# A change to a kernel

A Trainium2 kernel in raw Bass. Each change is traced through the code before it is run; then its result is given, and at the end why.

## The inputs

The reference program's inputs, by name, type and shape:

~~~text
x: float32 [16, 112, 256]
ctx_1024: float32 [16, 375, 256]
mask_Bx1xS2_ik1: int32 [16, 1, 375]
L0_xattn_Wq: float32 [256, 256]
L0_xattn_bq: float32 [256]
L0_xattn_Wk: float32 [256, 256]
L0_xattn_bk: float32 [256]
L0_xattn_Wv: float32 [256, 256]
L0_xattn_bv: float32 [256]
L0_xattn_Wo: float32 [256, 256]
L0_xattn_bo: float32 [256]
L0_xattn_g0: float32 [256]
L0_xattn_beta0: float32 [256]
L0_ffn_gate_w: float32 [256, 8]
L0_ffn_gate_b: float32 [8]
L0_ffn_rw1: float32 [8, 256, 512]
L0_ffn_rb1: float32 [8, 512]
L0_ffn_rw2: float32 [8, 256, 512]
L0_ffn_rb2: float32 [8, 512]
L0_ffn_rw3: float32 [8, 512, 256]
L0_ffn_rb3: float32 [8, 256]
L0_ffn_sw1: float32 [2, 256, 512]
L0_ffn_sb1: float32 [2, 512]
L0_ffn_sw2: float32 [2, 256, 512]
L0_ffn_sb2: float32 [2, 512]
L0_ffn_sw3: float32 [2, 512, 256]
L0_ffn_sb3: float32 [2, 256]
L1_xattn_Wq: float32 [256, 256]
L1_xattn_Wk: float32 [256, 256]
L1_xattn_Wv: float32 [256, 256]
L1_xattn_Wo: float32 [256, 256]
L1_ffn_W: float32 [256, 256]
L1_ffn_b: float32 [256]
L1_ffn_V_r: float32 [256, 32]
L1_ffn_C: float32 [256, 32]
~~~

## The kernel

This version passes the check below. Parts that the changes do not touch are left out, as marked.

~~~python
from contextlib import ExitStack
import concourse.bass as bass
from concourse import mybir
F32 = mybir.dt.float32
BF16 = mybir.dt.bfloat16
I32 = mybir.dt.int32
ALU = mybir.AluOpType
AX_X = mybir.AxisListType.X
ACT = mybir.ActivationFunctionType
P = 128
B, S, D = 16, 112, 256
K = 375
# ... lines 13 to 15 left out
C = D // P
G = 4
NG = B // G
GS = G * S
E, SE, H = 8, 2, 512
HM = H // P
NH, HD = 16, 16
NT_E = B * S // P
REGION = B * S + P
ROWS = E * REGION + E * P
DONE = tuple((2 * (i + 1) * GS + E * (P - 1)) // P for i in range(NG))
NTILE = DONE[-1]
SEG = NG * E
# ... lines 29 to 39 left out
def wait_alone(eng, always, semaphore, value):
    value = eng.to_reg(value)
    eng.wait_ge(always, 1)
    eng.wait_ge(semaphore, value)
def first_layer(nc, ctx, stages, then, dram, x_res, xh_moe, weight1, weight2, slots, expert_row, row_base, weights, mhalf, ps, bank, ident, ones, tiles_ready, scattered, new_semaphore, pool_semaphore, block):
    def sb(name, shape, dt=F32):
        return ctx.enter_context(nc.sbuf_tensor(name, shape, dt))
    def sem(name):
        return new_semaphore(name)
    rw1, rw2, rw3 = weights
    (ctxT, ctxn, mask_i, drop, keep, sc, scm, probs, pT, uT, qT, xhT, xh), (wk1, wv1, cT, ka, kr, va), (sw1, sw2, sw3, gluT) = stages
    add = drop
# ... lines 52 to 82 left out
    before = sb("before", [S, S])
# ... lines 84 to 109 left out
    first = sb("first", [S, SEG + 1])
# ... lines 111 to 132 left out
    s.update({n: pool_semaphore(n) for n in ("mask_in0", "mask_in1")})
# ... lines 134 to 142 left out
    experts, second = then(s)
    @block.sync
    def _(sp):
# ... lines 146 to 149 left out
        def load_context(i, j):
            b = i * G + j
            sp.dma_start(ctxT[:, j, :, :], dram["ctx_t"][b].rearrange("(c p) k -> p c k", p=P)).then_inc(s[f"ctx_in{j}"], 16)
            for rows in (slice(0, S), slice(S, KC)):
                sp.dma_start(ctxn[rows, j, :, :], dram["ctx"][b].rearrange("(c p) d -> p c d", p=KC)[rows]).then_inc(s[f"ctx_in{j}"], 16)
# ... lines 155 to 178 left out
        for dst, name in ((g0_b, "g0"), (beta_b, "beta0")):
            sp.dma_start(dst[:], dram[name].rearrange("(o n) -> o n", o=1).to_broadcast([S, D])).then_inc(s["small_in"], 16)
# ... lines 181 to 183 left out
        sp.dma_start(sb3_b[:], dram["sb3"].rearrange("(o e) n -> o e n", o=1).to_broadcast([S, SE, D])).then_inc(s["small_in"], 16)
# ... lines 185 to 191 left out
        for dst, name in ((before, "before"), (iota, "iota"), (lower, "lower"), (steps, "steps"), (tiles, "tiles"), (region, "region"), (partition, "partition")):
            sp.dma_start(dst[:], dram[name]).then_inc(s["route_in"], 16)
        sp.wait_ge(s["zeros_ready"], 1)
        sp.dma_start(dram["xg"][E * REGION:ROWS, :].rearrange("(t p) d -> p t d", p=P),
                     zeros[:].unsqueeze(1).to_broadcast([P, E, D])).then_inc(s["idle_rows"], 16)
# ... lines 197 to 208 left out
        def load_weights(dst, name, sign):
            for e in range(E):
                sp.dma_start(dst[:, e, :, :], dram[name][e].rearrange("(c p) n -> p c n", p=P)).then_inc(s[sign], 16)
# ... lines 212 to 224 left out
    def _(pool):
        n = Count()
        def load_mask(b):
            pool.dma_start(mask_i[:, b % 2, :], dram["mask"][b].to_broadcast([S, K])).then_inc(s[f"mask_in{b % 2}"], 16)
# ... lines 229 to 245 left out
        def add_bias(i):
            pool.wait_ge(s["sb3_ready"], 2)
            pool.wait_ge(s["xh1_ready"], (i + 1) * G)
            pool.tensor_tensor(x_res[:, i * G:(i + 1) * G, :], x_res[:, i * G:(i + 1) * G, :],
                               sb3_b[:, 0, :].unsqueeze(1).to_broadcast([S, G, D]), ALU.add).then_inc(s["sb3_added"], 1)
# ... lines 251 to 264 left out
        def scatter(i, batches=range(G)):
            pool.wait_ge(s["slots_ready"], i + 1)
            for b in (i * G + j for j in batches):
                for k in range(2):
                    pool.indirect_dma_start(out=dram["xg"], out_offset=bass.IndirectOffsetOnAxis(ap=places[0:S, k, b:b + 1], axis=0),
                                            in_=xh_moe[:, b, :], in_offset=None).then_inc(scattered, 16)
# ... lines 271 to 293 left out
        for e in range(E):
            if e % 2 == 0:
                pool.wait_ge(s["p12_ps"], (NG - 1) * U + G + e // 2 + 1)
            pool.indirect_dma_start(out=dram["xg"], out_offset=bass.IndirectOffsetOnAxis(ap=pads[:, e:e + 1], axis=0),
                                    in_=zeros[:], in_offset=None).then_inc(scattered, 16)
# ... lines 299 to 301 left out
    def _(v):
        V, done = nc.vector, s["dve"]
# ... lines 304 to 314 left out
        def normalized(what, i, dst, sign):
            v.wait_ge(s["mv_ready"], NORMS[what, i] + 1)
            v.wait_ge(s["rstd_ready"], NORMS[what, i] + 1)
            for j in range(G):
                V.tensor_scalar(dst(j), x_res[:, i * G + j, :], mv[:, j, 0:1], rstd[:, j:j + 1],
                                ALU.subtract, ALU.mult).then_inc(sign, 1)
# ... lines 321 to 366 left out
        def scaled(i, at):
            v.wait_ge(s["rstd_ready"], NORMS["a", i] + 1)
            for j in range(G):
                v.wait_ge(done, at - (G - 1 - j))
                V.scalar_tensor_tensor(o_sb[:, j, :], o_sb[:, j, :], rstd[:, j:j + 1], beta_b[:], ALU.mult, ALU.add).then_inc(done, 1)
                n()
        def added(i, at):
            for j in range(G):
                v.wait_ge(done, at - (G - 1 - j))
# ... lines 376 to 382 left out
        def glu(i, m):
# ... lines 384 to 386 left out
            V.scalar_tensor_tensor(gluT[:, m, :], bank[up_in(i, m)[1]][:, 0:GS], sb12[:, 1, m:m + 1], silu[:, m % 2, :],
                                   ALU.add, ALU.mult).then_inc(s["glu_ready"], 1)
# ... lines 389 to 393 left out
        def keys(b):
# ... lines 395 to 397 left out
            V.tensor_tensor(kr[:], ps[:, 2:4, 0:KP], ka[:, b % 2, 0, :, :], ALU.subtract).then_inc(s["k_read"], 1)
# ... lines 399 to 469 left out
        def tiles_counted():
            V.memset(upto[:, 0, :], 0.0).then_inc(done, 1)
            v.wait_ge(done, n())
            V.tensor_tensor(over[:], counts[:].rearrange("p g e -> p (g e)").unsqueeze(2).to_broadcast([S, SEG, NT_E]),
                            steps[:].unsqueeze(1).to_broadcast([S, SEG, NT_E]), ALU.is_gt).then_inc(done, 1)
# ... lines 475 to 481 left out
            V.tensor_tensor(prod[:], lower[:].unsqueeze(1).to_broadcast([S, NG, E, E]),
                            ntile[:].unsqueeze(2).to_broadcast([S, NG, E, E]), ALU.mult).then_inc(done, 1)
# ... lines 484 to 486 left out
            V.tensor_tensor(first[:, 0:SEG].rearrange("p (g e) -> p g e", e=E), before_e[:],
                            before_g[:, 0:NG].unsqueeze(2).to_broadcast([S, NG, E]), ALU.add).then_inc(done, 1)
            V.tensor_copy(first[:, SEG:], before_g[:, NG:]).then_inc(done, 1)
            n()
            n()
        def segments_begun():
            v.wait_ge(done, n.now())
            V.tensor_tensor(started[:], tiles[:].unsqueeze(2).to_broadcast([S, NTILE, SEG]),
                            first[:, 1:].unsqueeze(1).to_broadcast([S, NTILE, SEG]), ALU.is_ge).then_inc(done, 1)
# ... lines 496 to 498 left out
        def experts_of_tiles():
# ... lines 500 to 507 left out
            V.tensor_scalar(at_first[:, SEG:], first[:, SEG:], -float(P), float(E * REGION), ALU.mult, ALU.add).then_inc(done, 1)
            n(2)
            v.wait_ge(done, n())
            V.tensor_copy(expert_row[:], expert_f[0:1, :]).then_inc(tiles_ready, 1)
            V.tensor_tensor(jump[:], at_first[:, 1:], at_first[:, 0:SEG], ALU.subtract).then_inc(done, 1)
            n()
        def rows_of_tiles():
            v.wait_ge(done, n.now())
            V.tensor_tensor(started[:], started[:], jump[:].unsqueeze(1).to_broadcast([S, NTILE, SEG]), ALU.mult).then_inc(done, 1)
# ... lines 517 to 519 left out
        def moves_of_tiles():
# ... lines 521 to 523 left out
            V.tensor_copy(row_base[:], base_f[0:1, :]).then_inc(tiles_ready, 1)
            V.scalar_tensor_tensor(shift[:], tiles[:], float(P), base_f[:], ALU.mult, ALU.subtract).then_inc(done, 1)
            n()
        def tiles_behind(k):
            v.wait_ge(done, n.now())
            V.tensor_tensor(behind, slot_f[:, k, :].unsqueeze(2).to_broadcast([S, B, NTILE]),
                            base_f[:].unsqueeze(1).to_broadcast([S, B, NTILE]), ALU.subtract).then_inc(done, 1)
# ... lines 531 to 581 left out
        at = n.now()
        scaled(0, at)
        at = n.now()
# ... lines 585 to 587 left out
        for i in range(1, NG):
# ... lines 589 to 624 left out
            at = n.now()
            glu(i - 1, 6)
            scaled(i, at)
            at = n.now()
# ... lines 629 to 680 left out
    def _(a):
        A = nc.scalar.activation
# ... lines 683 to 686 left out
        a.dma_start(ident[:], dram["identity"]).then_inc(s["ident_in"], 16)
        def turned_over(what, i, dst):
            for c in range(C):
                a.wait_ge(s["T_ps"], TURNS[what, i] * C + (c + 1))
                A(dst[:, c, :], bank[6 + c][:, 0:GS], ACT.Copy).then_inc(s["T_ready"], 1)
        def queries(i):
            for m in range(C):
                a.wait_ge(s["q_ps"], i * C + (m + 1))
                A(qT[:, m, :], bank[4 + m][:, 0:GS], ACT.Identity, bias=bqk[:, m:m + 1]).then_inc(s["q_ready"], 1)
        def gates_in_rows(i):
            a.wait_ge(s["lr_ps"], i + 1)
            A(lg_row[:], bank[6][0:E, 0:GS], ACT.Identity, bias=gb[:, 0:1]).then_inc(s["lr_ready"], 1)
        def exps(b):
            j = b % G
            a.wait_ge(s["max_ready"], b + 1)
            A(probs[:, b % 2, :], scm[:, b % 2, :], ACT.Exp, bias=nmx[:, j:j + 1], accum_out=rsum[:, j:j + 1]).then_inc(s["p_ready"], 1)
        def p_out(b):
# ... lines 704 to 706 left out
            A(pT[:, b % 2, :], bank[6][0:KC, 0:NKC * S], ACT.Copy).then_inc(s["pT_ready"], 1)
        def silus(i, m):
            a.wait_ge(s["p12_ps"], i * U + (m + 1))
            if i or m >= 2:
                a.wait_ge(s["glu_ready"], i * U + (m - 1))
            A(silu[:, m % 2, :], bank[up_in(i, m)[0]][:, 0:GS], ACT.Silu, bias=sb12[:, 0, m:m + 1]).then_inc(s["silu_ready"], 1)
        def keys(b):
# ... lines 714 to 716 left out
            A(ka[:, b % 2, 0, :, :], ps[:, 2:4, 0:KP], ACT.Copy).then_inc(s["k1_ready"], 1)
        def values(b):
# ... lines 719 to 723 left out
            A(va[0:KC, b % 2, 2, :, 0:HD], bank[hi][0:KC, 0:D].rearrange("p (h d) -> p h d", d=HD), ACT.Copy).then_inc(s["v_ready"], 1)
# ... lines 725 to 745 left out
        def gates_up(i):
            a.wait_ge(s["sub_ready"], i + 1)
            A(gates[:], gates[:], ACT.Exp).then_inc(s["exp_ready"], 1)
# ... lines 749 to 800 left out
    def _(t):
        mm = nc.tensor.matmul
# ... lines 803 to 844 left out
        def gates_over(i):
            t.wait_ge(s["lr_ready"], i + 1)
            for j in range(G):
                last = nc.tensor.transpose(bank[7][0:S, j * E:(j + 1) * E], lg_row[0:E, j * S:(j + 1) * S], ident[0:E, 0:E])
            last.then_inc(s["l_ps"], 1)
        def p_T(b):
            t.wait_ge(s["p_ready"], b + 1)
            t.wait_ge(s["pT_ready"], b)
            for k in range(NKC):
                last = nc.tensor.transpose(bank[6][0:KC, k * S:(k + 1) * S], probs[:, b % 2, k * KC:(k + 1) * KC], ident[0:S, 0:S])
            last.then_inc(s["pT_ps"], 1)
        def u(b):
# ... lines 857 to 859 left out
            for m in range(C):
                for k in range(NKC):
                    last = mm(bank[7][:, m * S:(m + 1) * S], ctxn[:, j, k, m * P:(m + 1) * P], pT[:, b % 2, k * S:(k + 1) * S],
                              start=k == 0, stop=k == NKC - 1)
            last.then_inc(s["u_ps"], 1)
        def o(b):
            t.wait_ge(s["uT_ready"], b + 1)
            for c in range(C):
                last = mm(bank[7][0:S, D:2 * D], uT[:, b % 2, c * S:(c + 1) * S], wvo[:, c, :], start=c == 0, stop=c == C - 1)
            last.then_inc(s["o_ps"], 1)
        def up(i, m):
            if m == 0:
                t.wait_ge(s["shared_in"], 48)
                t.wait_ge(s["sh_read"], i * G)
                if i == 0:
                    t.wait_ge(s["v_ready"], G)
            elif i < NG - 1:
                t.wait_ge(s["glu_ready"], i * U + m)
            elif m > 1:
                t.wait_ge(s["glu_ready"], i * U + (m - 1))
            e, h = divmod(m, HM)
            for k, w in enumerate((sw1, sw2)):
                for c in range(C):
                    last = mm(bank[up_in(i, m)[k]][:, 0:GS], w[:, e, c, h * P:(h + 1) * P], x1T[:, c, :], start=c == 0, stop=c == C - 1)
            last.then_inc(s["p12_ps"], 1)
        def down(i, j):
            b = i * G + j
            if j < 2:
                t.wait_ge(s["glu_ready"], i * U + U)
            else:
                t.wait_ge(s["sh_read"], b - 1)
            for m in range(U):
                e, h = divmod(m, HM)
                last = mm(bank[j % 2][0:S, 0:D], gluT[:, m, j * S:(j + 1) * S], sw3[:, e, h, :], start=m == 0, stop=m == U - 1)
            last.then_inc(s["sh_ps"], 1)
        def keys(b):
# ... lines 896 to 899 left out
            for m in range(C):
                for c in range(C):
                    last = mm(ps[:, 2 + m, 0:KP], wk1[:, c, m * P:(m + 1) * P], cT[:, b % 3, c, :], start=c == 0, stop=c == C - 1)
            last.then_inc(s["k_ps"], 1)
        def values(b):
# ... lines 905 to 908 left out
            for k in range(NKC):
                for c in range(C):
                    last = mm(bank[values_in(b)[k // 2]][0:KC, (k % 2) * D:(k % 2 + 1) * D], cT[:, b % 3, c, k * KC:(k + 1) * KC],
                              wv1[:, c, :], start=c == 0, stop=c == C - 1)
            last.then_inc(s["v_ps"], 1)
        def positions(i):
            t.wait_ge(s["both_ready"], i + 1)
            row = both[:].rearrange("p b e -> p (b e)")
            mm(bank[6][0:S, 0:GE], before[:], row, start=True, stop=True)
            mm(bank[6][:, GE:2 * GE], ones[0:S, :], row, start=True, stop=True).then_inc(s["pos_ps"], 1)
        t.wait_ge(s["qk_in"], 16 * 2)
        for c in range(C):
            for k in range(C):
                mm(bank[c][:, 0:D], wq_t[:, k, c * P:(c + 1) * P], wk_t[:, k, :], start=k == 0, stop=k == C - 1)
        t.wait_ge(s["fold_in"], 16 * 4)
        for c in range(C):
            for k in range(C):
                mm(bank[2 + c][:, 0:D], wv_t[:, k, c * P:(c + 1) * P], wo[:, k, :], start=k == 0, stop=k == C - 1)
        for c in range(C):
            for k in range(C):
                mm(bank[4][:, c:c + 1], wk_t[:, k, c * P:(c + 1) * P], cols[:, 0, k:k + 1], start=k == 0, stop=k == C - 1)
        for c in range(C):
            for k in range(C):
                mm(bank[4][:, C + c:C + c + 1], wq_t[:, k, c * P:(c + 1) * P], cols[:, 1, k:k + 1], start=k == 0, stop=k == C - 1)
        t.wait_ge(s["rep_ready"], 2 * C)
        for k in range(C):
            mm(bank[5][0:S, D:D + 1], rep[:, 0, k, :], cols[:, 1, k:k + 1], start=k == 0, stop=k == C - 1)
        for k in range(C):
            mm(bank[5][0:S, 0:D], rep[:, 1, k, :], wo[:, k, :], start=k == 0, stop=False)
        mm(bank[5][0:S, 0:D], ones[0:1, 0:S], bo_row[:], start=False, stop=True).then_inc(s["fold_ps"], 1)
# ... lines 939 to 969 left out
        for i in range(1, NG):
# ... lines 971 to 989 left out
            up(i - 1, 0)
            u(b + 1)
            up(i - 1, 1)
            p_T(b + 2)
            o(b + 1)
            up(i - 1, 2)
            u(b + 2)
            up(i - 1, 3)
            p_T(b + 3)
            o(b + 2)
            up(i - 1, 4)
# ... lines 1001 to 1003 left out
            up(i - 1, 5)
            o(b + 3)
            up(i - 1, 6)
# ... lines 1007 to 1010 left out
            up(i - 1, 7)
            if i > 1 and b < NV:
                values(b)
            down(i - 1, 0)
            if i + 1 < NG:
                keys(b + 1)
                down(i - 1, 1)
                values(b + 1)
                down(i - 1, 2)
# ... lines 1020 to 1024 left out
                down(i - 1, 3)
# ... lines 1026 to 1036 left out
        down(i - 1, 1)
        positions(i)
        down(i - 1, 2)
        keys(14)
        down(i - 1, 3)
        up(i, 0)
        keys(15)
        for m in range(1, U):
            up(i, m)
        for j in range(G):
            down(i, j)
        t.wait_ge(s["sh_read"], B)
        t.wait_ge(s["k_read"], B)
        t.wait_ge(s["v_ready"], NV)
        t.wait_ge(s["slots_ready"], NG)
# ... lines 1052 to 1065 stand in the diff
    def sync(sp):
        sp.wait_ge(tiles_ready, 2)
        sp.wait_ge(scattered, 16 * (2 * B + E))
        for n in range(NTILE):
            q = n % 2
            at = sp.value_load(row_base[0:1, n:n + 1], min_val=0, max_val=ROWS - P)
            if n >= 2:
                sp.wait_ge(s["rT_ps"], n - 1)
            sp.dma_start(rows[:, q, :], xg[bass.ds(at, P), :]).then_inc(s[f"rows_in{q}"], 16)
# ... lines 1075 to 1081 stand in the diff
        def load_bias(n):
            e = pool.value_load(expert_row[0:1, n:n + 1], min_val=0, max_val=E - 1)
            pool.dma_start(rb3[:, n % 2, :], dram["rb3"][bass.ds(e, 1), :].to_broadcast([P, D])).then_inc(s[f"rb3_in{n % 2}"], 16)
        def store(n):
            pool.wait_ge(s["y_ready"], n + 1)
            pool.dma_start(yscr[n * P:(n + 1) * P, :], y[:, n % 2, :]).then_inc(s[f"y_out{n % 2}"], 16)
        load_bias(0)
        load_bias(1)
        for n in range(NTILE):
            store(n)
            if n + 2 < NTILE:
                load_bias(n + 2)
# ... lines 1094 to 1106 stand in the diff
        def back(n):
            q = n % 2
            if n >= 2:
                v.wait_ge(s[f"y_out{q}"], n // 2 * 16)
            v.wait_ge(s[f"rb3_in{q}"], (n // 2 + 1) * 16)
            v.wait_ge(s["y_ps"], n + 1)
            V.tensor_tensor(y[:, q, :], bank[6][:, 0:D], rb3[:, q, :], ALU.add).then_inc(s["y_ready"], 1)
        front(0)
        for n in range(NTILE):
            if n + 1 < NTILE:
                front(n + 1)
            back(n)
            beside(n + 1)
    def scalar(a, beside):
        A = nc.scalar.activation
# ... lines 1122 to 1143 stand in the diff
            q = n % 2
            t.wait_ge(s[f"rows_in{q}"], (n // 2 + 1) * 16)
            if n:
                t.wait_ge(s["rT_ready"], n)
            for c in range(C):
                last = nc.tensor.transpose(bank[0][:, c * P:(c + 1) * P], rows[:, q, c * P:(c + 1) * P], ident[:])
# ... lines 1150 to 1192 stand in the diff
    DEPTH = 3 * 2 * HD
    QUAD = 4
    yscr, kscr, vscr, qscr = (dram[n] for n in ("yscr", "kscr", "vscr", "qscr"))
    ((cT_1, cT_2, kst_1, vt, qst_1, kst_2, kst_3, va, pT, outT, heads, xhL, mxh, mr, mparts, mT, rec),
     (wq1, wo1, wf, vrT, cfT, bf_b, identb, stat, mv, rstd, yg, xh, xhT, qa, qr, kst_0, qst_0, wv1, cT_0)) = tensors
    kst, qst, cT = (kst_0, kst_1, kst_2, kst_3), (qst_0, qst_1), (cT_1, cT_0, cT_2)
    s = {n: new_semaphore("d_" + n) for n in (
        "weights_in", "wf_ps", "wf_ready", "identb_ready", "below_ready", "scaled", "added", "mixed", "xh_ready",
        "q_ps", "q1_ready", "q2_ready", "q3_ready", "q_out", "qs_in0", "qs_in1",
        "k_in0", "k_in1", "k_in2", "k_in3", "v_in0", "v_in1", "s_ps", "s_max", "m_ready", "mT_ps", "mT_ready", "clear", "ones_ready",
        "mrow_in0", "mrow_in1", "st_ps", "p_ready", "pv_ps", "outT_ready", "out_ps", "heads_ready", "o_ps", "x3_ready", "bf_added",
        "f_ps", "fl_ps", "bl_added", "res_ready", "res_out")}
    s.update({n: pool_semaphore("d_" + n) for n in ("y_in0", "y_in1", "y_in2", "y_in3")})
    s.update({n: first[n] for n in ("mv_ready", "rstd_ready", "T_ps", "T_ready", "dve", "pool", "cT_in0", "cT_in1", "cT_in2", "wv1_in",
# ... lines 1207 to 1217 left out
    AHEAD, LAST = slice(0, G - 1), slice(G - 1, G)
    TAIL = TN + 10 * C
    def pair_uses():
        for b in range(B - 1):
            what, i = blocks_in(b)
            ahead = [("score", b + 2, g) for g in range(8)] if b + 2 < B else [None] * 8
            uses = ahead[0:2] + [("out", b - 1) if b else None] + ahead[2:4] + [("over", what, i) if what else None]
            uses += ahead[4:7] + [("product", what, i) if what else None] + ahead[7:8]
            yield from (use for use in uses if use is not None)
    PAIR = {("score", b, g): g % 2 for b in range(2) for g in range(8)}
    PAIR.update({use: n % 2 for n, use in enumerate(pair_uses())})
# ... lines 1229 to 1252 left out
    def mT_at(b):
        at = ps[0:3 * NH, 7, GS:GS + S // 2] if b else ps[0:3 * NH, 0, 0:S // 2]
        return at.bitcast(BF16)
# ... lines 1256 to 1290 left out
    def sync(sp):
# ... lines 1292 to 1303 left out
        sp.wait_ge(routed["p2_ps"], NTILE)
# ... lines 1305 to 1321 left out
    def add_bias(pool, i):
        pool.wait_ge(s["xh_ready"], (NORMS["f", i] + 1) * G)
        pool.wait_ge(s["weights_in"], 16 * 6)
        at = x_res[:, i * G:(i + 1) * G, :]
        nc.gpsimd.tensor_tensor(at, at, bf_b[:].unsqueeze(1).to_broadcast([S, G, D]), ALU.add).then_inc(s["bf_added"], 1)
    def rstd_of(pool, n, norm, js=slice(0, G)):
# ... lines 1328 to 1331 left out
    def gather(pool, i, j):
        b = i * G + j
        for q in range(2):
            pool.wait_ge(routed[f"y_out{q}"], (DONE[i] + 1 - q) // 2 * 16)
        if i:
            pool.wait_ge(s["mixed"], 2 * (b - G + 1))
        for k in range(2):
            pool.indirect_dma_start(out=yg[:, j, k, :], out_offset=None, in_=yscr[0:DONE[i] * P, :],
                                    in_offset=bass.IndirectOffsetOnAxis(ap=slots[0:S, k, b:b + 1], axis=0)).then_inc(s[f"y_in{j}"], 16)
# ... lines 1341 to 1355 left out
    def gpsimd(pool, n):
# ... lines 1357 to 1384 left out
        rstd_of(pool, n, NORMS["f", i] + 1, LAST)
    def mean_var(v, n, i, js=slice(0, G)):
# ... lines 1387 to 1408 left out
    def vector_beside(v, n, m):
        if m == 13:
            v.tensor_copy(identb[:], ident[:]).then_inc(s["identb_ready"], 1)
# ... lines 1412 to 1422 left out
    def vector(v, n):
        V, done = nc.vector, s["dve"]
        def maximum(b, g):
            v.wait_ge(s["s_ps"], b * 8 + (g + 1))
            p = 2 * PAIR["score", b, g]
            V.tensor_reduce(mxh[:, 2 * g:2 * g + 2], ps[0:S, p:p + 2, 0:K], axis=AX_X, op=ALU.max).then_inc(s["s_max"], 1)
# ... lines 1429 to 1445 left out
        def finish(b):
            v.wait_ge(s["out_ps"], b + 1)
            out_ps = out_bank(b)[0:S, :].rearrange("p (h d) -> p h d", d=32)
            V.reciprocal(rec[:].unsqueeze(2), out_ps[:, :, HD:HD + 1]).then_inc(s["heads_ready"], 1)
            v.wait_ge(s["heads_ready"], b * 2 + 1)
            V.tensor_tensor(heads[:, b, :].rearrange("p (h d) -> p h d", d=HD), out_ps[:, :, 0:HD],
                            rec[:].unsqueeze(2).to_broadcast([S, NH, HD]), ALU.mult).then_inc(s["heads_ready"], 1)
# ... lines 1453 to 1456 left out
        def attended(i, js=slice(0, G)):
            for j in range(js.start, js.stop):
                at, count = part_of("o", i, j)
                v.wait_ge(s["o_ps"], i * G + count)
                V.tensor_tensor(x_res[:, i * G + j, :], at, x_res[:, i * G + j, :], ALU.add).then_inc(s["x3_ready"], 1)
        def bias_added(js):
            v.wait_ge(s["xh_ready"], NORMS["f", NG - 1] * G + js.stop)
            v.wait_ge(s["weights_in"], 16 * 6)
            at = x_res[:, (NG - 1) * G + js.start:(NG - 1) * G + js.stop, :]
            V.tensor_tensor(at, at, bf_b[:].unsqueeze(1).to_broadcast([S, js.stop - js.start, D]), ALU.add).then_inc(s["bl_added"], 1)
        def results(i, js=slice(0, G)):
            if i < NG - 1:
                v.wait_ge(s["bf_added"], i + 1)
            else:
                v.wait_ge(s["bl_added"], 1 + (js == LAST))
            for j in range(js.start, js.stop):
                at, count = part_of("f", i, j)
# ... lines 1474 to 1477 left out
                V.tensor_tensor(x_res[:, i * G + j, :], at, x_res[:, i * G + j, :], ALU.add).then_inc(s["res_ready"], 1)
# ... lines 1479 to 1529 left out
        v.wait_ge(s["x3_ready"], i * G + LAST.stop)
# ... lines 1531 to 1537 left out
    def query_out(a, i, m, at):
# ... lines 1539 to 1541 left out
        nc.scalar.activation(qr[:, m, :], at[:, 0:GS], ACT.Copy, scale=0.25).then_inc(s["q1_ready"], 1)
    def chunk_out(a, what, i, c, at):
        a.wait_ge(s["T_ps"], TN + TURNS[what, i] * C + (c + 1))
        nc.scalar.activation(xhT[:, c, :], at[:, 0:GS], ACT.Copy).then_inc(s["T_ready"], 1)
# ... lines 1546 to 1554 left out
    def scalar_beside(a, m):
        if m == 3:
            a.wait_ge(first["sh_read"], B)
# ... lines 1558 to 1560 left out
        if 3 <= m < 6:
            dst, name = ((vrT, "vr_t"), (cfT, "cf_t"), (wf, "wf_t"))[m - 3]
            a.dma_start(dst[:], dram[name].rearrange("(c p) n -> p c n", p=P) if dst is wf else dram[name]).then_inc(s["weights_in"], 16)
        elif 6 <= m < 8:
            dst, name = ((wq1, "wq1_t"), (wo1, "wo1_t"))[m - 6]
            a.dma_start(dst[:], dram[name].rearrange("(c p) n -> p c n", p=P)).then_inc(s["weights_in"], 16)
        elif m == 8:
            a.dma_start(bf_b[:], dram["bf"].rearrange("(o n) -> o n", o=1).to_broadcast([S, D])).then_inc(s["weights_in"], 16)
# ... lines 1569 to 1585 left out
    def scalar(a):
        A = nc.scalar.activation
        def late_values(b):
# ... lines 1589 to 1591 left out
            A(va[:, b - NV, 2, :, 0:HD], bank[hi][0:KC, 0:D].rearrange("p (h d) -> p h d", d=HD), ACT.Copy).then_inc(s["v_ready"], 1)
# ... lines 1593 to 1595 left out
        def ahead_turned(k, banks):
            for c in range(C):
                a.wait_ge(s["T_ps"], TAIL + k + c + 1)
                A(xhL[:, c, 0:AHEAD.stop * S], banks[c][:, 0:AHEAD.stop * S], ACT.Copy).then_inc(s["T_ready"], 1)
        def last_turned(k):
            a.wait_ge(s["T_ps"], TAIL + k + 1)
            A(xhL[:, :, AHEAD.stop * S:GS], bank[6][:, 0:C * S].rearrange("p (c t) -> p c t", c=C), ACT.Copy).then_inc(s["T_ready"], 1)
        def scaled(i, js):
            for j in js:
                b = i * G + j
                a.wait_ge(s[f"y_in{j}"], (i + 1) * 32)
                for k, w in enumerate((weight1, weight2)):
                    A(yg[:, j, k, :], yg[:, j, k, :], ACT.Copy, scale=w[:, b:b + 1]).then_inc(s["scaled"], 1)
        def exps(b, q, ks=range(NKC)):
            for k in ks:
                a.wait_ge(s["st_ps"], (b * 4 + q) * NKC + (k + 1))
                A(pT[:, q % 2, k, :], bank[4 + k][0:KC, 0:QUAD * S], ACT.Exp).then_inc(s["p_ready"], 1)
        def keep_outputs(b):
            a.wait_ge(s["pv_ps"], b + 1)
            A(outT[:].rearrange("p q t -> p (q t)"), bank[7][:, 0:GS], ACT.Copy).then_inc(s["outT_ready"], 1)
# ... lines 1616 to 1679 left out
    def tensor_beside(t, m, part):
        if m == 12 and part == 0:
            t.wait_ge(s["weights_in"], 16 * 6)
# ... lines 1683 to 1702 left out
    def tensor(t):
        mm = nc.tensor.matmul
# ... lines 1705 to 1725 left out
        def project(what, i, w, sign):
            t.wait_ge(s["T_ready"], TN + TURNS[what, i] * C + C)
            for j in range(G):
                for c in range(C):
                    last = mm(o_of(PAIR["product", what, i], j), xhT[:, c, j * S:(j + 1) * S], w[:, c, :], start=c == 0, stop=c == C - 1)
                last.then_inc(s[sign], 1)
# ... lines 1732 to 1772 left out
        t.wait_ge(routed["y_ready"], NTILE)
# ... lines 1774 to 1865 left out
        def ahead_over(src, banks):
            for c in range(C):
                for j in range(AHEAD.stop):
                    last = nc.tensor.transpose(banks[c][:, j * S:(j + 1) * S], src[:, j, c * P:(c + 1) * P], ident[0:S, 0:S])
                last.then_inc(s["T_ps"], 1)
        def last_over(src):
            for c in range(C):
                last = nc.tensor.transpose(bank[6][:, c * S:(c + 1) * S], src[:, LAST.start, c * P:(c + 1) * P], ident[0:S, 0:S])
            last.then_inc(s["T_ps"], 1)
        def project_part(what, js, w):
            for j in range(js.start, js.stop):
                at = o_of(PAIR["product", what, NG - 1], j) if j < LAST.start else bank[4][0:S, 0:D]
                for c in range(C):
                    last = mm(at, xhL[:, c, j * S:(j + 1) * S], w[:, c, :], start=c == 0, stop=c == C - 1)
                last.then_inc(s["o_ps" if what == "o" else "fl_ps"], 1)
        def project_one(i, j):
            for c in range(C):
                last = mm(o_of(PAIR["product", "f", i], j), xhT[:, c, j * S:(j + 1) * S], wf[:, c, :], start=c == 0, stop=c == C - 1)
# ... lines 1884 to 1902 left out
        project_part("o", slice(0, 1), wo1)
        transposed(b, 3)
        project_part("o", slice(1, AHEAD.stop), wo1)
# ... lines 1906 to 1916 left out
        project_part("o", LAST, wo1)
        t.wait_ge(s["T_ready"], TAIL + 2 * C + 1)
        t.wait_ge(s["x3_ready"], i * G + AHEAD.stop)
        project_part("f", slice(0, AHEAD.stop), wf)
# ... lines 1921 to 1925 left out
        project_part("f", LAST, wf)
    return {"sync": sync, "gpsimd": gpsimd, "vector": vector, "scalar": scalar, "tensor": tensor, "gpsimd_beside": gpsimd_beside,
            "vector_beside": vector_beside, "scalar_beside": scalar_beside, "tensor_beside": tensor_beside}
def build_program(nc, dram, outs):
    with ExitStack() as ctx, ExitStack() as semaphores:
        def sb(name, shape, dt=F32):
            return ctx.enter_context(nc.sbuf_tensor(name, shape, dt))
        def sem(name):
            return semaphores.enter_context(nc.semaphore(name))
        def named(stack, tensors):
            return [stack.enter_context(nc.sbuf_tensor(name, shape, dt)) for name, shape, dt in tensors]
        ps = ctx.enter_context(nc.psum_tensor("ps", [P, 8, 512], F32))
        bank = [ps[:, k, :] for k in range(8)]
        ident = sb("ident", [P, P])
# ... lines 1940 to 1945 left out
        expert_row = sb("expert_row", [1, NTILE], I32)
        row_base = sb("row_base", [1, NTILE], I32)
        always, tiles_ready, scattered = sem("always"), sem("tiles_ready"), sem("scattered")
        nc.sync.sem_inc(always, 1)
        dram = dict(dram)
        for name, shape, dt in (
                ("xg", [ROWS, D], F32), ("yscr", [NTILE * P, D], F32), ("kscr", [B, 3, P, C * KP], BF16),
# ... lines 1953 to 1964 left out
                ("ctxT", [P, G, C, KP], F32), ("ctxn", [KC, G, NKC, D], F32), ("mask_i", [S, 2, K], I32), ("drop", [S, G, K], F32),
                ("keep", [S, G, K], F32), ("sc", [S, 2, K], F32), ("scm", [S, 2, K], F32), ("probs", [S, 2, K], F32),
                ("pT", [KC, 2, NKC * S], F32), ("uT", [P, 2, C * S], F32), ("qT", [P, C, GS], F32), ("xhT", [P, C, GS], F32),
                ("xh", [S, G, D], F32)))
            named(lent, (("to_64K", [P, 336], F32),))
            projected = named(lent, (
                ("wk1", [P, C, D], F32), ("wv1", [P, C, D], F32), ("cT", [P, 3, C, KP], F32), ("ka", [P, 2, 3, C, KP], BF16),
                ("kr", [P, C, KP], F32), ("va", [P, 2, NKC, NH, HD + 1], F32)))
        weights = named(ctx, (("rw1", [P, E, C, H], F32), ("rw2", [P, E, C, H], F32), ("rw3", [P, E, HM, D], F32)))
        lent = ExitStack()
        sw1, sw2, xh_moe, sw3, gluT = named(lent, (
# ... lines 1976 to 1992 stand in the diff
        block = ctx.enter_context(nc.Block())
        first_layer(nc, lent, (attention, projected, (sw1, sw2, sw3, gluT)), then, dram, x_res, xh_moe, weight1, weight2,
                    slots, expert_row, row_base, weights, mhalf, ps, bank, ident, ones, tiles_ready, scattered, sem, sem, block)
def lay_out(inputs):
    import numpy as np
    a = {k: np.asarray(v) for k, v in inputs.items()}
    t = lambda w: np.ascontiguousarray(w.T)
    x0, f0, x1, f1 = "L0_xattn_", "L0_ffn_", "L1_xattn_", "L1_ffn_"
    ctx_t = np.zeros((B, D, KP), np.float32)
    ctx_t[:, :, :K] = a["ctx_1024"].transpose(0, 2, 1)
    out = {
        "x": a["x"], "ctx": a["ctx_1024"], "ctx_t": ctx_t, "mask": a["mask_Bx1xS2_ik1"],
        "wq_t": t(a[x0 + "Wq"]), "wk_t": t(a[x0 + "Wk"]), "wv_t": t(a[x0 + "Wv"]), "wo0": a[x0 + "Wo"],
        "identity": np.eye(P, dtype=np.float32),
    }
    out["wv1_t"], out["wo1_t"] = (t(a[x1 + n]) for n in ("Wv", "Wo"))
    by_feature = np.arange(D).reshape(NH // C, C, HD).transpose(1, 2, 0).reshape(-1)
    out["wk1_t"], out["wq1_t"] = (t(a[x1 + n][by_feature]) for n in ("Wk", "Wq"))
    out["wf_t"], out["vr_t"], out["cf_t"], out["bf"] = t(a[f1 + "W"]), t(a[f1 + "V_r"]), t(a[f1 + "C"]), a[f1 + "b"]
    out["before"] = np.triu(np.ones((S, S), np.float32), 1)
    out["iota"] = np.tile(np.arange(E, dtype=np.float32), (S, 1))
    out["lower"] = np.tile(np.tril(np.ones((E, E), np.float32), -1), (S, 1, 1))
    out["steps"] = np.tile(P * np.arange(NT_E, dtype=np.float32), (S, 1))
    out["region"] = np.tile(REGION * np.arange(E, dtype=np.float32), (P, 1))
    out["partition"] = np.arange(P, dtype=np.float32)[:, None]
    out["tiles"] = np.tile(np.arange(NTILE, dtype=np.float32), (S, 1))
    out["qkv_bias"] = np.stack([a[x0 + n].reshape(C, P).T for n in ("bq", "bk", "bv")], 1)
    out["sb12"] = np.stack([a[f0 + n].reshape(SE * HM, P).T for n in ("sb1", "sb2")], 1)
    for n in ("bo", "g0", "beta0"):
# ... lines 2022 to 2028 stand in the diff
    import numpy as np
    from concourse.bass_utils import run_bass_kernel_spmd
    nc = bacc.Bacc("TRN2", target_bir_lowering=False, num_devices=1)
    arrays = {f"in_{name}": a for name, a in lay_out(inputs).items()}
    dram = {name[3:]: nc.dram_tensor(name, a.shape, mybir.dt.from_np(a.dtype), kind="ExternalInput").ap()
            for name, a in arrays.items()}
    outs = {"out": nc.dram_tensor("out", (B, S, D), F32, kind="ExternalOutput").ap()}
    build_program(nc, dram, outs)
    got = run_bass_kernel_spmd(nc, [arrays], core_ids=[0])
    return got.results[0]["out"]
~~~

## The check

Each version is built for the chip and then run in the instruction-level simulator with its race detector on. The run must end, and the outputs must be finite and agree with the reference within bounds. A version can fail by a data race, a semaphore race, a deadlock, NaN or inf, wrong values, a read of memory that it has not written, or a refusal by the build. The simulator fills memory that was never written with NaN and refuses most reads of bytes that still belong to an earlier tile.

## Change 1, to the kernel above

~~~diff
--- before.py
+++ after.py
@@ -1052,14 +1052,14 @@
         t.wait_ge(s["rw_in"], 3 * 16 * E)
         experts["tensor"](t, second["tensor_beside"])
         second["tensor"](t)
-def routed_experts(nc, tensors, dram, expert_row, row_base, weights, ps, bank, ident, always, tiles_ready, scattered, new_semaphore, pool_semaphore):
+def routed_experts(nc, tensors, dram, expert_row, row_base, weights, weights_in, ps, bank, ident, always, tiles_ready, scattered, new_semaphore, pool_semaphore):
     def sem(name):
         return new_semaphore(name)
     rw1, rw2, rw3 = weights
-    h1, h2, rows, rowsT, rb12, rb3, y, gT = tensors
+    h1, h2, rows, rowsT, rb12, rb3, y, w12 = tensors
     s = {n: sem("c_" + n) for n in (
         "rows_in0", "rows_in1", "rT_ps", "rT_ready", "p1_ps", "p2_ps", "h1_ready", "silu_ready", "h2_ready",
-        "glu_ready", "gT_ps", "gT_ready", "y_ps", "y_ready", "bias_in0", "bias_in1")}
+        "glu_ready", "y_ps", "y_ready", "bias_in0", "bias_in1", "w1_ready", "w2_ready")}
     s.update({n: pool_semaphore("c_" + n) for n in ("y_out0", "y_out1", "rb3_in0", "rb3_in1")})
     xg, yscr = dram["xg"], dram["yscr"]
     LAST = NTILE - 1
@@ -1075,7 +1075,7 @@
             e = sp.value_load(expert_row[0:1, n:n + 1], min_val=0, max_val=E - 1)
             if n >= 2:
                 sp.wait_ge(s["h2_ready"], n - 1)
-            sp.dma_start(rb12[:, q, :], dram["rb12"][bass.ds(e, 1), :].to_broadcast([P, 2 * H])).then_inc(s[f"bias_in{q}"], 16)
+            sp.dma_start(rb12[:, q, :], dram["rb12"][bass.ds(e, 1), :].rearrange("o (p x) -> (o p) x", p=P)).then_inc(s[f"bias_in{q}"], 16)
     def gpsimd(pool, beside):
         pool.wait_ge(tiles_ready, 2)
         pool.wait_ge(scattered, 16 * (2 * B + E))
@@ -1094,13 +1094,19 @@
             beside(n + 1)
     def vector(v, beside):
         V = nc.vector
+        def by_block(at):
+            return at.rearrange("p (m t) -> p m t", m=HM)
+        def bias(q, k):
+            return rb12[:, q, k * HM:(k + 1) * HM].unsqueeze(2).to_broadcast([P, HM, P])
         def front(n):
             q = n % 2
             v.wait_ge(s[f"bias_in{q}"], (n // 2 + 1) * 16)
             v.wait_ge(s["p1_ps"], n + 1)
-            V.tensor_tensor(h1[:, q, :], bank[1 + 2 * q], rb12[:, q, 0:H], ALU.add).then_inc(s["h1_ready"], 1)
+            V.tensor_tensor(by_block(h1[:, q, :]), by_block(bank[1 + 2 * q]), bias(q, 0), ALU.add).then_inc(s["h1_ready"], 1)
             v.wait_ge(s["p2_ps"], n + 1)
-            V.tensor_tensor(h2[:, q, :], bank[2 + 2 * q], rb12[:, q, H:2 * H], ALU.add).then_inc(s["h2_ready"], 1)
+            if n >= 2:
+                v.wait_ge(s["y_ps"], n - 1)
+            V.tensor_tensor(by_block(h2[:, q, :]), by_block(bank[2 + 2 * q]), bias(q, 1), ALU.add).then_inc(s["h2_ready"], 1)
             v.wait_ge(s["silu_ready"], n + 1)
             v.wait_ge(s["h2_ready"], n + 1)
             V.tensor_tensor(h2[:, q, :], h1[:, q, :], h2[:, q, :], ALU.mult).then_inc(s["glu_ready"], 1)
@@ -1122,22 +1128,35 @@
         def rowsT_out(n):
             a.wait_ge(s["rT_ps"], n + 1)
             A(rowsT[:, n % 2, :], bank[0][:, 0:C * P], ACT.Copy).then_inc(s["rT_ready"], 1)
-        def gT_out(n):
-            a.wait_ge(s["gT_ps"], n + 1)
-            A(gT[:, n % 2, :], bank[5], ACT.Copy).then_inc(s["gT_ready"], 1)
         def silu(n):
             a.wait_ge(s["h1_ready"], n + 1)
             A(h1[:, n % 2, :], h1[:, n % 2, :], ACT.Silu).then_inc(s["silu_ready"], 1)
+        def expert_of(n):
+            return a.value_load(expert_row[0:1, n:n + 1], min_val=0, max_val=E - 1)
+        def weights_out(n, e, k):
+            if n:
+                a.wait_ge(s[("p1_ps", "p2_ps")[k]], n)
+            A(w12[:, k, :, :], (rw1, rw2)[k][:, e, :, :], ACT.Copy).then_inc(s[("w1_ready", "w2_ready")[k]], 1)
+        a.wait_ge(tiles_ready, 1)
+        e = expert_of(0)
+        a.wait_ge(weights_in, 3 * 16 * E)
+        for k in range(2):
+            weights_out(0, e, k)
         rowsT_out(0)
         rowsT_out(1)
+        e = expert_of(1)
+        weights_out(1, e, 0)
         silu(0)
+        weights_out(1, e, 1)
         for n in range(LAST):
             if n + 2 < NTILE:
                 rowsT_out(n + 2)
-            gT_out(n)
+                e = expert_of(n + 2)
+                weights_out(n + 2, e, 0)
             silu(n + 1)
+            if n + 2 < NTILE:
+                weights_out(n + 2, e, 1)
             beside(a, n + 1)
-        gT_out(LAST)
     def tensor(t, beside):
         mm = nc.tensor.matmul
         def rows_T(n):
@@ -1150,43 +1169,38 @@
             last.then_inc(s["rT_ps"], 1)
         def expert_of(n):
             return t.value_load(expert_row[0:1, n:n + 1], min_val=0, max_val=E - 1)
-        def up(n, e):
+        def up(n):
             q = n % 2
             t.wait_ge(s["rT_ready"], n + 1)
-            for k, (w, sign) in enumerate(((rw1, "p1_ps"), (rw2, "p2_ps"))):
-                for c in range(C):
-                    last = mm(bank[1 + 2 * q + k], rowsT[:, q, c * P:(c + 1) * P], w[:, e, c, :], start=c == 0, stop=c == C - 1)
+            for k, (ready, sign) in enumerate((("w1_ready", "p1_ps"), ("w2_ready", "p2_ps"))):
+                t.wait_ge(s[ready], n + 1)
+                for m in range(HM):
+                    block = slice(m * P, (m + 1) * P)
+                    for c in range(C):
+                        last = mm(bank[1 + 2 * q + k][:, block], w12[:, k, c, block], rowsT[:, q, c * P:(c + 1) * P], start=c == 0, stop=c == C - 1)
                 last.then_inc(s[sign], 1)
-        def hidden_T(n):
+        def down(n, e):
             q = n % 2
             t.wait_ge(s["glu_ready"], n + 1)
-            for m in range(HM):
-                last = nc.tensor.transpose(bank[5][:, m * P:(m + 1) * P], h2[:, q, m * P:(m + 1) * P], ident[:])
-            last.then_inc(s["gT_ps"], 1)
-        def down(n, e):
-            q = n % 2
-            t.wait_ge(s["gT_ready"], n + 1)
             if n:
                 t.wait_ge(s["y_ready"], n)
             for m in range(HM):
-                last = mm(bank[6][:, 0:D], gT[:, q, m * P:(m + 1) * P], rw3[:, e, m, :], start=m == 0, stop=m == HM - 1)
+                last = mm(bank[6][:, 0:D], h2[:, q, m * P:(m + 1) * P], rw3[:, e, m, :], start=m == 0, stop=m == HM - 1)
             last.then_inc(s["y_ps"], 1)
         t.wait_ge(tiles_ready, 2)
         rows_T(0)
         rows_T(1)
         e = expert_of(0)
-        up(0, e)
+        up(0)
         for n in range(1, NTILE):
             ahead = expert_of(n)
             if n + 1 < NTILE:
                 rows_T(n + 1)
-            hidden_T(n - 1)
-            up(n, ahead)
+            up(n)
             beside(t, n, 0)
             down(n - 1, e)
             beside(t, n, 1)
             e = ahead
-        hidden_T(LAST)
         down(LAST, e)
     return {"sync": sync, "gpsimd": gpsimd, "vector": vector, "scalar": scalar, "tensor": tensor}, s
 def second_layer(nc, tensors, first, routed, dram, out, x_res, weight1, weight2, slots, mhalf, ps, bank, ident, new_semaphore, pool_semaphore):
@@ -1976,17 +1990,18 @@
             ("sw1", [P, SE, C, H], F32), ("sw2", [P, SE, C, H], F32), ("xh_moe", [S, B, D], F32), ("sw3", [P, SE, HM, D], F32),
             ("gluT", [P, SE * HM, GS], F32)))
         def then(first):
+            (w12,) = named(ctx, (("w12", [P, 2, C, H], F32),))
             of_experts = named(ctx, (
                 ("h1", [P, 2, H], F32), ("h2", [P, 2, H], F32),
-                ("rows", [P, 2, D], F32), ("rowsT", [P, 2, C * P], F32), ("rb12", [P, 2, 2 * H], F32), ("rb3", [P, 2, D], F32),
-                ("y", [P, 2, D], F32), ("gT", [P, 2, H], F32)))
+                ("rows", [P, 2, D], F32), ("rowsT", [P, 2, C * P], F32), ("rb12", [P, 2, 2 * HM], F32), ("rb3", [P, 2, D], F32),
+                ("y", [P, 2, D], F32)))
             ahead = named(ctx, (
                 ("wq1", [P, C, D], F32), ("wo1", [P, C, D], F32), ("wf", [P, C, D], F32), ("vrT", [32, D], F32), ("cfT", [32, D], F32),
                 ("bf_b", [S, D], F32), ("identb", [P, P], BF16), ("d_stat", [S, G, 6], F32), ("d_mv", [S, G, 2], F32),
                 ("d_rstd", [S, G], F32), ("yg", [S, G, 2, D], F32), ("d_xh", [S, G, D], F32), ("d_xhT", [P, C, GS], F32),
                 ("qa", [P, 3, C, GS], BF16), ("qr", [P, C, GS], F32), ("kst_0", [P, NH, KP], BF16),
                 ("qst_0", [P, NH, GS], BF16), ("d_wv1", [P, C, D], F32), ("cT_0", [P, C, KP], F32)))
-            experts, routed = routed_experts(nc, of_experts, dram, expert_row, row_base, weights, ps, bank, ident, always,
+            experts, routed = routed_experts(nc, of_experts + [w12], dram, expert_row, row_base, weights, first["rw_in"], ps, bank, ident, always,
                                              tiles_ready, scattered, sem, sem)
             return experts, second_layer(nc, (own, ahead), first, routed, dram, outs["out"], x_res, weight1, weight2, slots, mhalf,
                                          ps, bank, ident, sem, sem)
@@ -2022,7 +2037,7 @@
         out[n] = a[x0 + n]
     for n in ("gate_w", "gate_b", "sw1", "sw2", "sw3", "sb3", "rw1", "rw2", "rw3", "rb3"):
         out[n] = a[f0 + n]
-    out["rb12"] = np.concatenate([a[f0 + "rb1"], a[f0 + "rb2"]], 1)
+    out["rb12"] = np.stack([a[f0 + n].reshape(E, HM, P) for n in ("rb1", "rb2")], 1).transpose(0, 3, 1, 2).reshape(E, P * 2 * HM)
     return {k: np.ascontiguousarray(v) for k, v in out.items()}
 def kernel(**inputs):
     import concourse.bacc as bacc
~~~

### Trace

1. Hunks in order.
 - `routed_experts` signature: gains `weights_in`; the eighth tensor becomes `w12`, replacing `gT`. Semaphores `gT_ps` and `gT_ready` go; `w1_ready` and `w2_ready` come.
 - sync: the `rb12` load becomes one [128, 8] block instead of a [128, 1024] broadcast.
 - vector: bias adds go block by block with a per-partition bias; new wait on `y_ps` before `h2` is written.
 - scalar: `gT_out` removed; `weights_out` copies the selected expert's `rw1`/`rw2` into `w12`.
 - tensor: `up` gives hidden x token in banks 1 to 4; `hidden_T` and bank 5 go; `down` reads `h2`.
 - allocation: `w12` first, `rb12` shrinks, `gT` goes.
 - `lay_out`: `rb12` reordered.

2. Mathematics of `up`. The stationary operand `w12[:, k, c, block]` is [128 features, 128 hidden]; the moving operand `rowsT[:, q, c*P:(c+1)*P]` is [128 features, 128 tokens]. The Trainium skill's tensor page gives `lhsT.T @ rhs`, so the output is [hidden, token], at columns `m*128..m*128+127`. `down` uses `h2[:, q, m*P:(m+1)*P]`, [hidden, token], against `rw3[:, e, m, :]`, giving [token, D] in bank 6. The transposes are no longer needed.

3. Four groups share one bank. Does the `start` of m=1 harm m=0? The skill's PSUM page says a first matmul clears bits over the bank, not data. Each group's c=0 and c=1 are issued together, so group 0 has finished adding before group 1 clears. Data of group 0 stays readable. Closed.

4. Bias layout. The stack of two (8,4,128) arrays on axis 1 is (8,2,4,128); `transpose(0, 3, 1, 2)` gives (8,128,2,4), flattened to 1024. `"o (p x) -> (o p) x"` with p=128 gives x=8 = k*4+m. `rb12[:, q, k*HM+m]` is thus the bias of hidden m*128+p. The broadcast along 128 tokens matches `by_block`, (128,4,128). The merged `o` has count 1. One PSUM input and one SBUF input on VectorE is legal.

5. `rb12` reuse: the load for tile n waits `h2_ready >= n-1`, met when the second add of tile n-2 is done; the first add precedes it on the same FIFO engine. `h2_ready` still rises once per tile.

6. `w12` first trips. Scalar: `wait_ge(tiles_ready, 1)`, then `expert_row` is loaded. The first `tiles_ready` increment sits on the copy to `expert_row`; `row_base` comes later on the same strict-FIFO engine, so 1 means `expert_row`. `wait_ge(weights_in, 3 * 16 * E)` = 384 is the full total, as the tensor engine waits. `weights_out(0, e, k)` fills both halves; `up(0)` waits `w1_ready >= 1`, then `w2_ready >= 1`.
 Tile 1: half 0 waits `p1_ps >= 1`, set by the last k=0 matmul of `up(0)`; matmuls complete in order. Half 1 waits `p2_ps >= 1`. Middle, scalar n=10: `weights_out(12, e, 0)` waits `p1_ps >= 12`, i.e. `up(11)`. Each half is overwritten only after its last reader.

7. Last trip. DONE[-1] = (3584 + 1016)//128 = 35, LAST = 34. Scalar n=32 writes tile 34; n=33 skips the copies and runs `silu(34)`. Each ready semaphore reaches 35, which `up(34)` wants.

8. Does dropping `hidden_T` from in front of `up(n)` expose banks 1 to 4 or `h1`? Tile n reuses banks `1+2q`, `2+2q` of tile n-2. `down(n-2)` was issued in trip n-1, before `up(n)`, and waited `glu_ready >= n-1`. That product follows both adds through `silu_ready` and `h2_ready`. So `front(n-2)` has read the banks, and its reading of `h1` ended before `p1_ps` reaches n+1. At n=2: `down(0)` stands in trip 1, ahead of `up(2)`. Closed.

9. `h2` is now read by `down(n-2)`. The new `v.wait_ge(s["y_ps"], n - 1)` stands ahead of the second add of `front(n)` for n>=2. y_ps = n-1 is set by the last matmul of `down(n-2)`. Closed by that line.

10. `rowsT_out(n + 2)` overwrites the half read by `up(n)`. It waits `rT_ps >= n+3`, from `rows_T(n+2)` issued in trip n+1 after `up(n)`. In-order matmuls close it.

11. Is there a cycle? Tensor trip n+1: `rows_T(n+2)` needs `rowsT_out(n+1)`, done one scalar trip earlier; `up(n+1)` needs weights n+1, also one trip earlier; `down(n)` needs `silu(n)` and `back(n-1)`. Vector `front(n+1)` needs `up(n+1)`, `down(n-1)` and `silu(n+1)`. Scalar trip n reaches `silu(n+1)` after waiting `p1_ps >= n+2`, which `up(n+1)` gives with no help from that trip. `down(n-1)` needs `back(n-2)`, earlier in the vector order. Start: scalar's `weights_out(1, e, 0)` waits `up(0)`, whose rows and both weight halves come before it. `front(1)` needs `silu(1)` but `down(0)` does not. No cycle among the printed waits; the bodies of `beside` are partly left out, but scalar's `beside(a, n + 1)` keeps its place after `silu(n+1)`, and tensor's `down(n)` needs no later scalar work.

12. What lies under `w12`? The lines that close the lent stack are left out. If they free it before `then`, the first tensor takes the place of `sw1`, and both are 2*2*512*4 = 8192 bytes. Last reader of `sw1` is first-layer `up(3, 7)`. Scalar's own `silus(3, 7)` waited `p12_ps >= 3*U + 8`, after both its groups, so a later scalar write there is ordered. `h1`, `h2` would cover `sw2`, written after `p1_ps`; `rows`, `rb12`, `rb3` would cover `xh_moe`, written after the full `scattered` wait.

13. Later tensors move down: w12 +8192, rb12 8192 to 64, gT -4096, so 4032 bytes less. Space shrinks. `wq1` and `wo1` would still fall on `xh_moe`; `bf_b` and neighbours fall on `sw3`, behind `first["sh_read"]`. The first-layer buffers beneath the higher tensors, and the early loads of `d_wv1` and `cT_0`, are in left-out lines; the shift there cannot be judged.

14. Users of removed signals: printed uses of `routed` are `p2_ps`, `y_out`, `y_ready`; none names `gT`. `p2_ps` at NTILE still means `rw1` and `rw2` are free, since each scalar copy precedes the matmuls that count. Losing `gT_out(LAST)` lets scalar start the second layer earlier, but `down(LAST)`, the last `rw3` reader, was not covered by that wait either. Semaphore count: two out, two in.

15. Legality: ACT reads SBUF at a register offset and writes SBUF, [P,2,512] both sides; fp32 throughout.

16. Weighing: no fault follows from the printed lines. The riskiest new access is the single-buffered `w12` overwrite, closed by `a.wait_ge(s[("p1_ps", "p2_ps")[k]], n)`; next is `h2`, closed by the `y_ps` wait. What remains is the moved address layout over unseen lines. The forecast is a pass.

Verdict before the run: it passes the check (chance of passing: 82 in 100).

### Result

The version passed the check. It also gave the right result on a Trainium2 chip.

## Why change 1 passed

A near version failed with a data race:

~~~text
RaceCondition: Single-core race (core 0)
WRITE(w12) without proper synchronization with prior op READ(xh_moe) that updates scattered to 160, but this WRITE only waited on scattered >= 128. The prior op is SDMA packets on SWDGE queue 0 (qPoolDynamic) engines 0,1,2,3,4,5,6,7,8,9,10,11,12,13,14,15 (#25 on engine 0).
Prior Instruction I-1653 :  PL DMACopy out=[dt.float32@xg_set:[[256, 16384], [1, 256]]] in=[dt.float32@xh_moe_set+1024:[[4096, 112], [1, 256]], dt.int32@places_set+20:[[32, 112], [1, 1]], R[Pool_last_index_1651]] queue=qPoolDynamic mode=Copy oob_is_err=True cce_op=AluOpType.bypass single_packet=False ant_dge_precooked=False  update:S[scattered]+=16
[cut]
~~~

From that version to this one:

~~~diff
--- before.py
+++ after.py
@@ -1991,8 +1991,9 @@
             ("gluT", [P, SE * HM, GS], F32)))
         def then(first):
+            (w12,) = named(ctx, (("w12", [P, 2, C, H], F32),))
             of_experts = named(ctx, (
                 ("h1", [P, 2, H], F32), ("h2", [P, 2, H], F32),
                 ("rows", [P, 2, D], F32), ("rowsT", [P, 2, C * P], F32), ("rb12", [P, 2, 2 * HM], F32), ("rb3", [P, 2, D], F32),
-                ("y", [P, 2, D], F32), ("w12", [P, 2, C, H], F32)))
+                ("y", [P, 2, D], F32)))
             ahead = named(ctx, (
                 ("wq1", [P, C, D], F32), ("wo1", [P, C, D], F32), ("wf", [P, C, D], F32), ("vrT", [32, D], F32), ("cfT", [32, D], F32),
@@ -2001,5 +2002,5 @@
                 ("qa", [P, 3, C, GS], BF16), ("qr", [P, C, GS], F32), ("kst_0", [P, NH, KP], BF16),
                 ("qst_0", [P, NH, GS], BF16), ("d_wv1", [P, C, D], F32), ("cT_0", [P, C, KP], F32)))
-            experts, routed = routed_experts(nc, of_experts, dram, expert_row, row_base, weights, first["rw_in"], ps, bank, ident, always,
+            experts, routed = routed_experts(nc, of_experts + [w12], dram, expert_row, row_base, weights, first["rw_in"], ps, bank, ident, always,
                                              tiles_ready, scattered, sem, sem)
             return experts, second_layer(nc, (own, ahead), first, routed, dram, outs["out"], x_res, weight1, weight2, slots, mhalf,
~~~

The rule comes from the message: a write must be ordered after an earlier DMA's read of the same bytes. The riskiest access is the first `weights_out`. ScalarE waits only `tiles_ready` at 1 and `weights_in`, while sync and Pool wait `scattered, 16 * (2 * B + E)`.

In the near version `w12` came last in `of_experts`. The tensors before it take 4096+4096+2048+2048+64+2048+2048 = 16448 bytes. Counted from the start of `sw1`, `xh_moe` spans 16384 to 32768, so `w12` began 64 bytes inside it. That base is likely, since the freeing lines are left out, but the message names this pair. I-1653 reads `xh_moe_set+1024`, batch 4, with `places_set+20`, k=1. That is the tenth scatter if none came out of order, matching 160. The write was ordered only after 128, the first eight.

`(w12,) = named(ctx, (("w12", [P, 2, C, H], F32),))` now comes first and fills exactly the 8192 bytes of `sw1`. Its readers are matmuls, and `silus` on the same engine waits `p12_ps` past them. The tensors of `of_experts` that now lie on `xh_moe` are written behind the full `scattered` wait: `rows`, `rb12` and `rb3` directly, `rowsT` and `y` through them. By the same count `wq1` to `cfT` also reach into `xh_moe`; `scalar_beside` loads them from m = 3 on, after ScalarE's waits on `p1_ps`, which follow the loads of `rows`. Reuse between tiles is closed by the `p1_ps`/`p2_ps` waits and, for `h2`, by the `y_ps` wait.

The trace in hindsight. The forecast was right. Step 12 decided it: `w12` replaces `sw1` byte for byte, and the scalar engine has already waited for its last reader. It did not draw the contrast that the near run supplies, that ScalarE's first copy has no full `scattered` wait and would race on `xh_moe`.

Recounted: 35 tiles, 384 for `weights_in`, 4032 bytes less.

Steps 12 and 13 rested on left-out freeing lines and early loads; step 11 rested on partly unseen `beside` bodies. The pass settles these doubts for the simulator, and the correct chip run shows no harm in that run. The near version on a chip: not run.

To carry over. When a new buffer is allocated over freed ones and written by an engine that skips the usual wait, add up its byte offset, and check that this engine itself is ordered after every reader of the bytes beneath, DMA reads included.
